# A change to a kernel

A Trainium2 kernel in raw Bass. Each change is traced through the code before it is run; then its result is given, and at the end why.

## The kernel

This version passes the check below. Parts that the changes do not touch are left out, as marked.

~~~python
from contextlib import ExitStack
import concourse.bass as bass
from concourse import mybir
F32 = mybir.dt.float32
I32 = mybir.dt.int32
U32 = mybir.dt.uint32
F16 = mybir.dt.float16
ALU = mybir.AluOpType
ACT = mybir.ActivationFunctionType
AX_X = mybir.AxisListType.X
P = 128
EPS = 1e-5
NODE_BLOCK = 125
RUN = 5
WINDOWS = 125
HOT_WINDOWS = 4
STEPS = 25
FIRST_GROUP = 2
HIDDEN = 24
SHARP = 21
FULL = 24
STATE_TOL = 2.0 ** -18
RSQRT_GUESS = 0x5F3759DF
def kernel_body(nc, x, src, dst, dst_src, w_gnn, b_gnn, U_i, V_i, b_i, U_c, V_c, b_c, U_o, V_o, b_o, out):
    N, D = x.shape
# ... lines 26 to 28 left out
    HH = H // P
    CHUNKS = N // STEPS
    NB = NODE_BLOCK
    BLOCKS = N // NB
# ... lines 33 to 40 left out
    WIN_ROWS = CHUNKS
    KEYS = RUN * BLOCKS
    OUTS = -(-WINDOWS // HOT_WINDOWS)
    GROUPS = WIN_BATCHES * OUTS
    KEYS_WIDE = GROUPS * HOT_WINDOWS
    LINE = 2 * D + 2
# ... lines 47 to 49 left out
    COLS = [(0, (CHUNKS + 1) // 2), ((CHUNKS + 1) // 2, CHUNKS)]
# ... lines 51 to 65 left out
    with ExitStack() as ctx:
        def sb(name, shape, dt=F32):
            return ctx.enter_context(nc.sbuf_tensor(name, shape, dt))
# ... lines 69 to 95 left out
        before = early(EDGE_ROWS, -(-ROW_PARTS * NW // 2), F16)[:, 0:ROW_PARTS * NW].rearrange("p (q w) -> p q w", q=ROW_PARTS)
# ... lines 97 to 113 left out
        h_start = sb("h_start", [P, HH, CHUNKS])
        C_START = RUN
        c_st = sb("c_st", [P, RUN + 1, HH, CHUNKS])
# ... lines 117 to 124 left out
        line = h_flat[0:NB, 0:BLOCKS * LINE // 2].bitcast(F16).rearrange("p (j f) -> p j f", f=LINE)
# ... lines 126 to 138 left out
        counts_all = sb("counts", [P, RUN, BLOCKS, P], F16)
# ... lines 140 to 148 left out
        open_f = sb("open_f", [1, 1])
        open_i = sb("open_i", [1, 1], I32)
        ones = sb("ones", [P, 1])
        ones16 = sb("ones16", [B_LOW + 1, NB], F16)
        minus_one = sb("minus_one", [NB, NB], F16)
# ... lines 154 to 166 left out
        h16 = sb("h16", [P, 2, HH, CHUNKS], F16)
# ... lines 168 to 176 left out
        z2 = sb("z2", [NB, 2, D])
        TB = 2
        z2T = sb("z2T", [P, 2, 2, DH, TB, NB], F16)
        n_half = COLS[0][1]
        gate = sb("gate", [P, 2, MT, n_half])
        ig = sb("ig", [P, 2, HH, n_half])
        hc = sb("hc", [P, 2, HH, n_half])
        tc = sb("tc", [P, 2, HH, n_half])
# ... lines 185 to 193 stand in the diff
        ps_sum = [bank[0], bank[1]]
        EARLY_SUMS = 8
        def sum_bank(turn):
            return bank[7] if turn == 0 else ps_sum[turn % 2]
        ps_zT = bank[5]
        ps_early = bank[7]
        ps_g = [bank[0], bank[1]]
        ps_x = [bank[2], bank[3]]
        ps_out = [bank[4], bank[6], bank[7]]
        ps_one = bank[5]
# ... lines 204 to 273 left out
        line_hi = sem("line_hi")
        line_left = sem("line_left")
# ... lines 276 to 322 left out
        c_ready = [sem(f"c_ready{i}") for i in range(2)]
        tc_ready = [sem(f"tc_ready{i}") for i in range(2)]
        h_ready = [sem(f"h_ready{i}") for i in range(2)]
# ... lines 326 to 329 left out
        near_ready = sem("near_ready")
        near_ps = sem("near_ps")
# ... lines 332 to 337 left out
        DONE = 3 * STEPS - RUN * FIRST_GROUP
        LAST_ROUND = DONE - STEPS
        POST = DONE - HIDDEN
        def slot_of(t):
            return (t - 1 + RUN * FIRST_GROUP) % STEPS
        def ends_round(t):
            return slot_of(t) == STEPS - 1 and t < DONE
        def c_before(t):
            return C_START if slot_of(t) == 0 else slot_of(t) % RUN
        def c_after(t):
            return C_START if ends_round(t) else (slot_of(t) + 1) % RUN
        def at_gx(t):
            return (t - 1) % STEPS
        def h_before(t):
            return h_start[:, :, :] if slot_of(t) == 0 else h_after(t - 1)
        def h_after(t):
            if ends_round(t):
                return h_start[:, :, :]
            return h_states[:, slot_of(t), :, :]
        def cols_after(t, q):
            c0, c1 = COLS[q]
            return (c0 + 1, min(c1 + 1, CHUNKS)) if ends_round(t) else (c0, c1)
        def h_step(t):
            return h_states[:, bass.ds(t, 1), :, :].rearrange("p t m k -> p (t m) k")
        def out_parts(t, q):
            step = t - LAST_ROUND - (2 if q == 1 else 3)
            parts = [(step, 1 - q)] if step >= 0 else []
# ... lines 365 to 371 stand in the diff
        assert FULL == HIDDEN
        FINISH_AT, NORM_AT, TURN_AT, HIGH_AT, LOW_AT = 36, 55, 53, 54, 63
        GATES_AT, GATES_STEP = 62, 8
# ... lines 375 to 442 left out
        def early_cols(t):
            n = CHUNKS - 1 if ends_round(t) else CHUNKS
            return slice(0, n), slice(CHUNKS - n, CHUNKS)
        def z_by_pool(j):
            return j >= 11 and j % 2 == 1 or j >= 20
# ... lines 448 to 467 stand in the diff
            g, i = divmod(k, OUTS)
            return g * WINDOWS + min(HOT_WINDOWS * i, WINDOWS)
        def early_bank(t, m0):
            return LATE_O if t >= LATE and m0 > 0 else ps_early
        def gates_bank(unit):
            return bank[4] if unit >= PAIRS * UNITS and unit < len(BATCHES) * UNITS and unit % 2 == 0 else bank[6]
# ... lines 474 to 483 left out
        def where_far(eng, general_blocks, rounds, outputs, first=None):
            eng.wait_ge(far_ready, 1)
            with eng.If(eng.value_load(far_i[0:1, 0:1], min_val=0, max_val=1) > 0):
# ... lines 487 to 497 left out
        def _(sp):
# ... lines 499 to 525 left out
            sp.dma_start(h_dram.rearrange("(j p) f -> p j f", p=NB), line).then_inc(line_stored, 16)
# ... lines 527 to 559 left out
        def _(pool):
# ... lines 561 to 573 left out
            nc.gpsimd.memset(ones[:, :], 1.0).then_inc(consts, 1)
# ... lines 575 to 591 left out
            nc.gpsimd.tensor_scalar(minus_one[:, :], ident[0:NB, 0:NB], -1.0, None, ALU.mult).then_inc(later_set, 1)
# ... lines 593 to 607 left out
            nc.gpsimd.memset(line[:, :, 2 * D:LINE], 1.0).then_inc(later_set, 1)
            pool.wait_ge(later_set, LATER)
            def first_norm(j):
                pool.wait_ge(rstd_ready, 1 + [j < j1 for j0, j1 in NORMS].index(True))
                pool.wait_ge(zT_ps, j - 3)
                nc.gpsimd.tensor_scalar(z[:, j % 4, :], x_sb[:, j, :], rstd[:, j:j + 1], shift[:, j:j + 1],
                                        ALU.mult, ALU.add).then_inc(z_pool, 1)
# ... lines 615 to 618 left out
            pool.wait_ge(edges_ps, len(TURN_KEYS))
# ... lines 620 to 624 left out
            def root(turn, j):
                y, t, v = rstd[:, j:j + 1], newton[:, j:j + 1], var_eps[:, j:j + 1]
                def link(ins):
                    roots[0] += 1
                    ins.then_inc(root_seq, 1)
                    pool.wait_ge(root_seq, roots[0])
# ... lines 631 to 637 left out
            def early_old_part(t):
# ... lines 639 to 644 left out
                nc.gpsimd.tensor_tensor(hc_w, h_start[:, :, :] if t >= SHARP else h16[:, 0, :, :], c_st[:, c_before(t), :, :], ALU.mult).then_inc(e_hc, 1)
            for turn in range(BLOCKS - 1):
                if turn == 3:
                    pool.wait_ge(edges_ps, len(KEY_ROUNDS))
                    nc.gpsimd.memset(c_st[:, :, :, :], 0.0).then_inc(e_start, 1)
# ... lines 650 to 656 left out
            def low_part(q, h, seen):
                c0, c1 = COLS[q]
                pool.wait_ge(h_ready[q], seen)
                pool.wait_ge(hi_ready[q], seen)
                nc.gpsimd.tensor_tensor(h16[:, 1, :, c0:c1], h[:, :, c0:c1], h16[:, 0, :, c0:c1],
                                        ALU.subtract).then_inc(lo_ready[q], 1)
# ... lines 663 to 667 left out
            for t in range(HIDDEN + 1, DONE + 1):
                n = t - HIDDEN
                for q in range(2):
                    if n - 1 + q > 0:
                        pool.wait_ge(c_ready[1 - q], n - 1 + q)
                    if n > 1:
                        pool.wait_ge(h_ready[q], n - 1)
# ... lines 675 to 696 left out
            def run_round(done, starts):
                pool.wait_ge(start_ready, starts)
                pool.sem_inc(waits_passed)
                def step(seen, before, after, c):
# ... lines 701 to 713 left out
        def _(act):
            act.dma_start(w_sb[:, 0:DH * D].rearrange("p (d h) -> p d h", d=DH),
                          w_gnn.rearrange("(a p) h -> p a h", p=P)).then_inc(w_in, 16)
            with nc.allow_non_contiguous_dma("bias to every partition"):
                act.dma_start(w_sb[:, DH * D:(DH + 1) * D], b_gnn.partition_broadcast(P)).then_inc(w_in, 16)
# ... lines 719 to 737 left out
            def line_high(t):
                act.wait_ge(line_ps, t + 1)
                nc.scalar.activation(line[:, t, D:2 * D], bank[t % 2][0:NB, 0:D], ACT.Copy).then_inc(line_hi, 1)
            def line_low(t):
                act.wait_ge(line_left, lows_act(t))
                nc.scalar.activation(line[:, t, 0:D], bank[t % 2][0:NB, 0:D], ACT.Copy).then_inc(line_low_act, 1)
# ... lines 744 to 762 left out
            nc.scalar.activation(sd[0:1, 0:1], ones[0:1, 0:1], ACT.Sqrt).then_inc(table_set, 1)
            act.wait_ge(scales_ready, 1)
            nc.scalar.activation(W16[:, 0, :, :], w_sb[:, 0:DH * D].rearrange("p (d h) -> p d h", d=DH), ACT.Copy,
                                 scale=w_scale[:, 0:1]).then_inc(w_hi, 1)
            nc.scalar.activation(b16[:, :], w_sb[0:B_LOW + 1, DH * D:(DH + 1) * D], ACT.Copy,
# ... lines 768 to 779 stand in the diff
                if j < BLOCKS:
                    act.wait_ge(zT_ps, j + 1)
                    if j >= 3:
                        act.wait_ge(line_ps, j - 2)
                    nc.scalar.activation(zT[:, j % 3, 0, :, :],
                                         bank[5 + j % 2][:, 0:DH * NB].rearrange("p (d n) -> p d n", d=DH),
                                         ACT.Copy).then_inc(zT_hi, 1)
                if j in TURN_KEYS:
# ... lines 788 to 797 stand in the diff
                if tile == 0:
                    act.wait_ge(gx_scales_ready, 4)
                    act.reg_load(gx_factor, gx_scale[0:1, 0:1].bitcast(I32))
                act.wait_ge(gx_ps, tile // 2 + 1)
                for half in range(2):
                    m = tile % MT
                    nc.scalar.activation(
                        gx[:, at:at + n, m, :],
                        gates_bank(tile // 2)[:, half * TB * NB:half * TB * NB + n * NB].rearrange(
# ... lines 807 to 830 left out
            def early_tanh(t):
# ... lines 832 to 835 left out
                nc.scalar.activation(tc_w[:, :, of], c_st[:, c_after(t), :, to], ACT.Tanh, scale=0.5).then_inc(e_tc, 1)
            UV_HIGH = (56, 62, 68, 74, 80, 86)
            for w in range(PLACES_END):
# ... lines 839 to 842 left out
                if w == 97:
                    act.wait_ge(unscales_ready, 3)
                    act.reg_load(gate_scale, w_unscale[0:1, 2:3].bitcast(I32))
                    nc.scalar.activation(tc[0:1, 0, 0, 0:1], ones[0:1, 0:1], ACT.Tanh).then_inc(table_set, 1)
# ... lines 847 to 904 left out
            def cell_tanh(q, turn, c, c0, c1):
                act.wait_ge(c_ready[q], turn)
# ... lines 907 to 977 left out
        def _(pe):
            pe.wait_ge(col_set, 1)
            for k in range(ROW_PARTS):
                pe.wait_ge(before_ready, k + 1)
                for b in range(WIN_BATCHES):
                    mm = nc.tensor.matmul(bank[7][0:WIN_ROWS, b:b + 1], before[:, k, b * WIN_ROWS:(b + 1) * WIN_ROWS],
                                          ones_col[0:EDGE_ROWS, 0:1], start=(k + b == 0), stop=(k == ROW_PARTS - 1),
                                          skip_group_check=True)
            mm.then_inc(before_ps, 1)
# ... lines 987 to 990 left out
            def turn_tops(n0, n1, to, times):
                pe.wait_ge(w_max_ready, times)
                for n in range(n0, n1):
                    mm = nc.tensor.transpose(to[0:1, (n - n0) * P:(n - n0 + 1) * P], w_max[:, n:n + 1], ident[:, :])
                mm.then_inc(w_max_turned, 1)
# ... lines 996 to 1005 left out
            def turn_keys(n):
# ... lines 1007 to 1012 left out
                for b in range(b0, b1):
                    for a in (PART, KEY):
                        mm = nc.tensor.transpose(edges_at(a, b), edge_columns(a, b), ident[:, :])
                mm.then_inc(edges_ps, 1)
# ... lines 1017 to 1025 left out
                                 start=True, stop=True).then_inc(count_ps, 1)
            def sums(turn, s):
                of = counts[turn // RUN % 2][:, turn % RUN, s, :]
                nc.tensor.matmul(sum_bank(turn)[:, 0:D + 1], of, line[:, s, D:2 * D + 1],
# ... lines 1030 to 1036 stand in the diff
                    else:
                        pe.wait_ge(z_ready, j + 1 - zs_pool(j))
                    if j >= 2:
                        pe.wait_ge(zT_ready, j - 1)
                    for d in range(DH):
                        mm = nc.tensor.transpose(bank[5 + j % 2][:, d * NB:(d + 1) * NB],
                                                 z[:, j % 4, d * P:(d + 1) * P], ident[0:NB, 0:NB])
                    mm.then_inc(zT_ps, 1)
# ... lines 1045 to 1052 stand in the diff
                        pe.wait_ge(w_split, 1)
                        pe.wait_ge(b_split, 1)
                    if t >= 2 and low_by_dve(t - 2):
                        pe.wait_ge(line_low_dve, lows_dve(t - 2))
                    elif t >= 2:
                        pe.wait_ge(line_low_act, lows_act(t - 2))
                    nc.tensor.matmul(bank[t % 2][0:NB, 0:D], ones16[:, :], b16[:, :], start=True, stop=False)
                    parts = [(d, w_part, z_part) for w_part, z_part in PRODUCTS for d in range(DH)]
                    for n, (d, w_part, z_part) in enumerate(parts):
# ... lines 1062 to 1077 stand in the diff
                    pe.wait_ge(line_low_act, lows_act(EARLY_SUMS - 1))
                    pe.wait_ge(line_low_dve, lows_dve(EARLY_SUMS - 1))
                    for s in range(EARLY_SUMS):
                        sums(0, s)
            def turn_z2(t):
# ... lines 1083 to 1085 left out
                for d in range(DH):
                    mm = nc.tensor.transpose(ps_zT[:, d * NB:(d + 1) * NB], z2[:, t % 2, d * P:(d + 1) * P],
                                             ident[0:NB, 0:NB])
                mm.then_inc(z2T_ps, 1)
            tile = 0
            def gates_x(n_blocks, buf, turned):
# ... lines 1092 to 1098 left out
                if at_unit == PAIRS * UNITS + 1:
                    pe.wait_ge(counted, GROUPS_S * OUTS)
                at_bank = gates_bank(at_unit)
                for n, (w_part, z_part) in enumerate(PRODUCTS):
                    if z_part == 1:
                        pe.wait_ge(z2T_ready, turned)
                    for half in range(2):
                        m = (tile + half) % MT
                        for d in range(DH):
                            mm = nc.tensor.matmul(at_bank[:, half * TB * NB:half * TB * NB + n_blocks * NB],
# ... lines 1109 to 1111 left out
                                                  skip_group_check=True)
                tile += 2
                mm.then_inc(gx_ps, 1)
            def early_products(t, m0, m1):
# ... lines 1116 to 1125 left out
                for v_part, h_part in parts:
                    mm = early_product(early_bank(t, m0), m0, m1, v_part, h_part)
                if not whole_ig:
                    mm.then_inc(e_ps, 1)
            def early_product(to, m0, m1, v_part, h_part):
                for m in range(m0, m1):
                    for d in range(HH):
                        mm = nc.tensor.matmul(to[:, (m - m0) * CHUNKS:(m - m0 + 1) * CHUNKS],
# ... lines 1134 to 1139 left out
            def set_bits(have=()):
                for q, (c0, c1) in enumerate(COLS):
                    for to, m in ((ps_g[q], 2 * HH), (ps_x[q], HH)):
                        if any(to is b for b in have):
                            continue
                        mm = nc.tensor.matmul(to[:, 0:m * (c1 - c0)], V16[:, 0, 0, 0:P],
                                              V16[:, 0, 0, 0:m * (c1 - c0)], start=True, stop=True)
                mm.then_inc(bits_set, 1)
            for w in range(PLACES_END):
# ... lines 1149 to 1156 left out
                if w == 108:
                    pe.wait_ge(keys_ready, WIN_BATCHES)
                    pe.wait_ge(uv_hi, 6)
                    nc.tensor.matmul(ps_early[:, 0:2 * HH * CHUNKS], V16[:, 0, 0, 0:P],
                                     V16[:, 0, 0, 0:2 * HH * CHUNKS], start=True, stop=True).then_inc(bits_early, 1)
                if w == BITS_LATE:
                    pe.wait_ge(counted, GROUPS_S * OUTS)
                    nc.tensor.matmul(LATE_O[:, 0:HH * CHUNKS], V16[:, 0, 0, 0:P],
                                     V16[:, 0, 0, 0:HH * CHUNKS], start=True, stop=True).then_inc(bits_late, 1)
# ... lines 1166 to 1179 left out
                if 0 <= t < BLOCKS and (t > 0 or s >= EARLY_SUMS):
# ... lines 1181 to 1183 left out
                    if s == 0:
                        if t % RUN == 0:
                            pe.wait_ge(counted, (t // RUN + 1) * OUTS)
# ... lines 1187 to 1190 left out
                    mm = sums(t, s)
                    if s == BLOCKS - 1:
                        mm.then_inc(sum_ps, 1)
# ... lines 1194 to 1199 left out
            def multiply(q, m0, m1, to, part, last):
# ... lines 1201 to 1203 left out
                for m in range(m0, m1):
                    for d in range(HH):
                        mm = nc.tensor.matmul(
# ... lines 1207 to 1229 left out
            def turn_out(step, d, states):
                n = outs[0]
                outs[0] += 1
                for q in range(2):
                    pe.wait_ge(h_ready[q], states)
                if n >= len(ps_out):
                    pe.wait_ge(out_ready, n - len(ps_out) + 1)
                nc.tensor.transpose(ps_out[n % len(ps_out)][0:CHUNKS, 0:P], h_states[:, step, d, :], ident[:, :]
                                    ).then_inc(hT_ready, 1)
            for t in range(HIDDEN + 1, DONE + 1):
                n = t - HIDDEN
                for q in range(2):
# ... lines 1242 to 1250 stand in the diff
                bank_sum = ps_sum[turn_block % 2]
                pe.wait_ge(x1_ready, turn_block - 1)
                run = j // G_RUN * G_RUN
                def one(e, b):
# ... lines 1255 to 1262 left out
                    nc.tensor.matmul(bank_sum[:, 0:D + 1], g_hot[:, b, :], g_rows[:, b, D:2 * D + 1],
                                     start=first, stop=False, skip_group_check=True)
                    nc.tensor.matmul(bank_sum[:, 0:D], g_hot[:, b, :], g_rows[:, b, 0:D],
                                     start=False, stop=last, skip_group_check=True).then_inc(g_used, 1)
                tiles_of(pe, one)
                pe.wait_ge(g_used, (j + 1) * EDGE_COLS)
                nc.tensor.matmul(ps_count[0][0:1, 0:1], covered[:, :], ones[:, 0:1], start=True, stop=True
# ... lines 1270 to 1278 left out
            def run_round(done, starts):
                def step(seen, turn):
# ... lines 1281 to 1292 left out
        def _(dve):
            seq = [0]
            linked = [dve_seq]
            def counted_op(ins):
                ins.then_inc(linked[0], 1)
                seq[0] += 1
            def settle():
                dve.wait_ge(linked[0], seq[0])
            def link(ins):
                counted_op(ins)
                settle()
# ... lines 1304 to 1323 left out
            def chunk_stats(j0, j1):
                for j in range(j0, j1):
                    if j % X_CHUNK == 0:
                        dve.wait_ge(x_in[j // X_CHUNK], 16 * len(SPLIT))
                    nc.vector.bn_stats(stats[:, j, :], x_sb[:, j, :]).then_inc(stats_ready, 1)
# ... lines 1329 to 1356 left out
            def scales(n0, n1, scale_to, of, times):
# ... lines 1358 to 1360 left out
                nc.vector.tensor_scalar(w_unscale[:, n0:n1].bitcast(I32), w_exp[:, n0:n1], -float(scale_to << 23), None,
                                        ALU.add).then_inc(unscales_ready, 1)
                nc.vector.tensor_scalar(w_scale[:, n0:n1].bitcast(I32), w_exp[:, n0:n1], -1.0,
                                        float((127 + 127 + scale_to) << 23), ALU.mult, ALU.add).then_inc(scales_ready, 1)
# ... lines 1365 to 1376 left out
            def split_weights():
                dve.wait_ge(w_hi, 1)
                nc.vector.scalar_tensor_tensor(out=W16[:, 1, :, :],
                                               in0=w_sb[:, 0:DH * D].rearrange("p (d h) -> p d h", d=DH),
                                               scalar=w_scale[:, 0:1], in1=W16[:, 0, :, :], op0=ALU.mult,
                                               op1=ALU.subtract).then_inc(w_split, 1)
                low = slice(B_LOW, B_LOW + 1)
                dve.wait_ge(b_hi, 1)
                nc.vector.scalar_tensor_tensor(out=b16[low, :], in0=w_sb[low, DH * D:(DH + 1) * D],
                                               scalar=w_scale[low, 0:1], in1=b16[low, :], op0=ALU.mult,
                                               op1=ALU.subtract).then_inc(b_split, 1)
            def window_starts(n):
                b0, b1 = KEY_ROUNDS[n]
                for b in range(b0, b1):
                    dve.wait_ge(win_rows_in[b], 16)
                    counted_op(nc.vector.scalar_tensor_tensor(
                        out=win_rows_f[:, b, :], in0=win_rows[:, b, :], scalar=col_thr[:, b:b + 1],
                        in1=ones[0:WIN_ROWS, 0:1].to_broadcast([WIN_ROWS, ROW_LEN]), op0=ALU.is_lt, op1=ALU.mult,
                        accum_out=in_row[:, b:b + 1]))
# ... lines 1396 to 1400 left out
            def edge_places(n):
# ... lines 1402 to 1414 left out
                nc.vector.scalar_tensor_tensor(out=key, in0=key, scalar=float(STEPS), in1=of_src,
                                               op0=ALU.mult, op1=ALU.add).then_inc(edges_placed, 1)
            def one_hots(k):
                if k % OUTS == 0:
                    dve.wait_ge(keys_ready, k // OUTS + 1)
                if k >= RING:
                    dve.wait_ge(count_ps, windows_of(k - RING + 1))
                pairs = kp[:, k, :, :].rearrange("p a (h g) -> p (a h) g", g=2)
                of = [P, HOT_WINDOWS, KEYS, 2]
                nc.vector.tensor_tensor(hots[:, k % RING, :, :, 0:KEYS, :].rearrange("p a h n g -> p (a h) n g"),
                                        iota[:, 0:KEYS, :].unsqueeze(1).to_broadcast(of),
                                        pairs.unsqueeze(2).to_broadcast(of), ALU.is_equal).then_inc(hot_ready, 1)
# ... lines 1427 to 1430 left out
            nc.vector.tensor_scalar(row_i, rows_ps, 1.0, 0.0, ALU.subtract, ALU.max).then_inc(rows_known, 1)
            counted_op(nc.vector.tensor_scalar(row_f, rows_ps, 1.0, 0.0, ALU.subtract, ALU.max))
            largest(0, 1)
            chunk_stats(0, 2)
            dve.wait_ge(consts, CONSTS)
            top(0, 1, bank[4], 1)
            chunk_stats(2, 3)
            scales(0, 1, 6, bank[4], 1)
            chunk_stats(3, 5)
            chunk_to_root(0)
            chunk_stats(5, 7)
# ... lines 1442 to 1444 left out
            def zT_low(t):
                dve.wait_ge(zT_hi, t + 1)
                nc.vector.tensor_tensor(zT[:, t % 3, 1, :, :],
                                        bank[5 + t % 2][:, 0:DH * NB].rearrange("p (d n) -> p d n", d=DH),
                                        zT[:, t % 3, 0, :, :], ALU.subtract).then_inc(zT_ready, 1)
            def line_low(t):
                dve.wait_ge(line_hi, t + 1)
                nc.vector.tensor_tensor(line[:, t, 0:D], bank[t % 2][0:NB, 0:D], line[:, t, D:2 * D],
                                        ALU.subtract).then_inc(line_low_dve, 1)
            def uv_extreme(n, w):
# ... lines 1455 to 1465 stand in the diff
                    window_starts(1)
                    chunk_to_root(1)
                if j == 2:
                    chunk_deviation(1)
                    window_starts(2)
                if j == 3:
                    chunk_stats(10, 13)
                if j in PLACE_KEYS:
                    edge_places(PLACE_KEYS.index(j))
# ... lines 1475 to 1494 stand in the diff
                    dve.wait_ge(scales_ready, 1)
                dve.wait_ge(sum_ps, turn + 1)
                number = sum_bank(turn)[0:NB, D:D + 1]
                link(nc.vector.tensor_scalar(inv[:, :], number, 1.0, w_scale[0:NB, 0:1], ALU.max, ALU.mult))
                link(nc.vector.reciprocal(inv[:, :], inv[:, :]))
                nc.vector.scalar_tensor_tensor(out=x_sb[:, j, :], in0=sum_bank(turn)[0:NB, 0:D], scalar=inv[:, 0:1],
                                               in1=x_sb[:, j, :], op0=ALU.mult, op1=ALU.add).then_inc(x1_ready, 1)
                dve.wait_ge(x1_ready, turn + 1)
                link(nc.vector.bn_stats(stats[:, j, :], x_sb[:, j, :]))
                link(nc.vector.bn_aggr(mv[:, j, :], stats[:, j, :]))
                link(to_root(j, j + 1))
                nc.vector.tensor_scalar(rstd[:, j:j + 1].bitcast(I32), var_eps[:, j:j + 1].bitcast(I32), -0.5,
                                        float(RSQRT_GUESS), ALU.mult, ALU.add).then_inc(guess_ready, 1)
            def last_root(j):
                y, t, v = rstd[:, j:j + 1], newton[:, j:j + 1], var_eps[:, j:j + 1]
                dve.wait_ge(guess_ready, BLOCKS)
                for three in (3.0, 12.0):
                    link(nc.vector.tensor_scalar(t, y, v, y, ALU.mult, ALU.mult))
                    link(nc.vector.tensor_scalar(y, t, -three, y, ALU.add, ALU.mult))
                link(nc.vector.tensor_scalar(t, y, v, y, ALU.mult, ALU.mult))
                link(nc.vector.tensor_scalar(t, t, -0.5 / 4096.0, 1.5 / 16.0, ALU.mult, ALU.add))
                dve.wait_ge(root_ready, BLOCKS - 1)
                nc.vector.tensor_tensor(y, y, t, ALU.mult).then_inc(root_ready, 1)
            def second_norm(j, turn):
# ... lines 1519 to 1523 left out
                nc.vector.tensor_scalar(z2[:, turn % 2, :], x_sb[:, j, :], mv[:, j, 0:1], rstd[:, j:j + 1],
                                        ALU.subtract, ALU.mult).then_inc(z2_ready, 1)
            def second_low(turn, buf, pos):
                dve.wait_ge(z2T_hi, turn + 1)
                nc.vector.tensor_tensor(z2T[:, buf, 1, :, pos, :],
                                        ps_zT[:, 0:DH * NB].rearrange("p (d n) -> p d n", d=DH),
                                        z2T[:, buf, 0, :, pos, :], ALU.subtract).then_inc(z2T_ready, 1)
            def count_covered():
# ... lines 1532 to 1537 left out
                nc.vector.tensor_reduce(covered[:, :], inside, AX_X, ALU.add).then_inc(covered_ready, 1)
# ... lines 1539 to 1545 left out
            def early_cell(t):
# ... lines 1547 to 1553 left out
                nc.vector.scalar_tensor_tensor(out=c_st[:, c_after(t), :, to], in0=hc_w[:, :, of], scalar=0.5,
                                               in1=ig_w[:, :, of], op0=ALU.mult, op1=ALU.add).then_inc(e_c, 1)
# ... lines 1556 to 1567 left out
            def early_exact(t):
# ... lines 1569 to 1571 left out
                nc.vector.scalar_tensor_tensor(out=to, in0=gate_w[:, 2 * HH:MT, :], scalar=1.0, in1=tc_w,
                                               op0=ALU.add, op1=ALU.mult).then_inc(e_h, 1)
# ... lines 1574 to 1577 left out
                nc.vector.tensor_tensor(h16[:, 1, :, :], to, h16[:, 0, :, :], ALU.subtract).then_inc(e_lo, 1)
            UV_LOW = {64: 0, 71: 1, 77: 2, 128: 3, 152: 4, 165: 5}
            for w in range(PLACES_END):
# ... lines 1581 to 1595 left out
                if w in UV_LOW:
# ... lines 1597 to 1599 left out
                    nc.vector.scalar_tensor_tensor(out=w16[:, 1, :, m * H:(m + 1) * H], in0=w_from[:, :, m, :],
                                                   scalar=uv_scale(m, u),
                                                   in1=w16[:, 0, :, m * H:(m + 1) * H], op0=ALU.mult,
                                                   op1=ALU.subtract).then_inc(uv_split, 1)
# ... lines 1604 to 1619 left out
            def cell(q, turn, c, c0, c1):
                dve.wait_ge(ig_ready[q], turn)
                nc.vector.scalar_tensor_tensor(out=c_st[:, c, :, c0:c1], in0=hc[:, q, :, 0:c1 - c0], scalar=0.5,
                                               in1=ig[:, q, :, 0:c1 - c0], op0=ALU.mult, op1=ALU.add
                                               ).then_inc(c_ready[q], 1)
# ... lines 1625 to 1627 left out
            def state_next(q, t):
# ... lines 1629 to 1632 left out
                if t == DONE:
                    nc.vector.sem_inc(hi_ready[q], 1)
                    state(q, h[:, :, c0:c1], n).then_inc(h_ready[q], 1)
                    return
                if not ends_round(t):
                    state(q, h16[:, 0, :, c0:c1], n).then_inc(hi_ready[q], 1)
                    state(q, h[:, :, c0:c1], n).then_inc(h_ready[q], 1)
# ... lines 1640 to 1650 left out
                if q == 0:
                    nc.vector.sem_inc(h_ready[0], 1)
                else:
                    state(1, h[:, :, c0:c1], n).then_inc(h_ready[1], 1)
            def state_low(q, t):
                c0, c1 = COLS[q]
                dve.wait_ge(h_ready[q], t - HIDDEN)
                dve.wait_ge(hi_ready[q], t - HIDDEN)
                nc.vector.tensor_tensor(h16[:, 1, :, c0:c1], h_after(t)[:, :, c0:c1], h16[:, 0, :, c0:c1],
                                        ALU.subtract).then_inc(lo_ready[q], 1)
            edges_set = [0]
# ... lines 1662 to 1672 stand in the diff
                outs[0] += 1
                dve.wait_ge(hT_ready, n + 1)
                cols = slice(d * P, (d + 1) * P)
                nc.vector.scalar_tensor_tensor(out=x_sb[:, step, cols], in0=ps_out[n % len(ps_out)][0:CHUNKS, 0:P],
                                               scalar=0.5, in1=x_sb[:, step, cols], op0=ALU.mult, op1=ALU.add
                                               ).then_inc(out_ready, 1)
            dve.wait_ge(sum_ps, BLOCKS)
            link(nc.vector.memset(h_start[:, :, 0:1], 0.0))
            for q in range(2):
                nc.vector.sem_inc(lo_ready[q], 1)
            for t in range(HIDDEN + 1, DONE + 1):
                n = t - HIDDEN
                def cell_after(q):
                    cell(q, n, c_after(t), *cols_after(t, q))
                if t == LAST_ROUND + 2:
                    dve.wait_ge(x1_stored, 16 * GROUPS_S)
                for q in range(2):
                    new_part(q, n)
                    if q == 0 and n > 1:
                        state_low(1, t - 1)
                    elif q == 1 and t < DONE:
# ... lines 1694 to 1723 stand in the diff
            def general_block(j):
                link(nc.vector.tensor_scalar(g_rel, g_key, -float(j * P), None, ALU.add))
                def one(e, b):
# ... lines 1727 to 1738 left out
            def general_blocks():
# ... lines 1740 to 1742 left out
                for of, row_length in ((g_src, NB), (g_dst, P)):
                    link(nc.vector.tensor_copy(g_rel, of))
# ... lines 1745 to 1755 left out
                nc.vector.memset(c_st[:, :, :, :], 0.0).then_inc(starts_zero, 1)
                dve.wait_ge(starts_zero, 2)
                linked[0], seq[0] = dve_seq, chain
            def run_round(done, starts):
                for q in range(2):
                    dve.wait_ge(h_ready[q], done + starts - 1)
                dve.wait_ge(lo_ready[0], done + starts - 1)
                last = h_states[:, STEPS - 1, :, :]
                for q, (c0, c1) in enumerate(COLS):
                    k0 = max(c0, 1)
                    nc.vector.tensor_copy(h_start[:, :, k0:c1], last[:, :, k0 - 1:c1 - 1]).then_inc(h_ready[q], 1)
                nc.vector.tensor_copy(c_st[:, C_START, :, 1:CHUNKS], c_st[:, STEPS % RUN, :, 0:CHUNKS - 1]
                                      ).then_inc(start_ready, 1)
                for q, (c0, c1) in enumerate(COLS):
                    dve.wait_ge(h_ready[q], done + starts)
# ... lines 1771 to 1774 left out
                def step(q, turn, h, c):
# ... lines 1776 to 1780 left out
                    state(q, h[:, :, c0:c1], c1 - c0).then_inc(h_ready[q], 1)
# ... lines 1782 to 1788 left out
            def outputs():
                for q in range(2):
                    dve.wait_ge(h_ready[q], POST + CHUNKS * (STEPS + 1))
# ... lines 1792 to 1817 left out
~~~

## The check

Each version is built for the chip and then run in the instruction-level simulator with its race detector on. The run must end, and the outputs must be finite and agree with the reference within bounds. A version can fail by a data race, a semaphore race, a deadlock, NaN or inf, wrong values, a read of memory that it has not written, or a refusal by the build. The simulator fills memory that was never written with NaN and refuses most reads of bytes that still belong to an earlier tile. The race detector takes semaphore waits and drains, with what follows from them, as order. Queue order serves between TensorE's matmuls and transposes, except in the row-tile case below; on another engine it does not order a compute instruction's write after an earlier compute instruction's read, whatever the distance. It also counts as data races, when nothing orders them, two engines on one PSUM bank and 32-partition quadrant, reads included; two matmuls from different row tiles of one tiling mode into one bank and quadrant; and two Pool instructions in which different Q7 cores both read or both write the same 16 partitions, the cores being counted from each operand's start partition. A wait on an engine's compute instruction covers its earlier compute instructions. Most reads of SBUF or PSUM bytes last written under another tensor's name are refused, padding included.

## Change 1, to the kernel above

~~~diff
--- before.py
+++ after.py
@@ -185,9 +185,10 @@
         def whole(t, m):
             return t[:, :, :, :].rearrange("p q m k -> p (q m k)")[:, 0:m * CHUNKS].rearrange("p (m k) -> p m k", m=m)
         gate_w, ig_w, hc_w, tc_w = whole(gate, MT), whole(ig, HH), whole(hc, HH), whole(tc, HH)
-        gap = counts_all[:, :, :, :].rearrange("p r t n -> p (r t n)")[:, 0:4 * HH * (CHUNKS - 1)].bitcast(F32).rearrange(
-            "p (a m k) -> p a m k", a=2, m=HH)
-        near = sb("near", [P, 1])
+        NEAR_TESTS = 6
+        near_hits = counts_all[:, :, :, :].rearrange("p r t n -> p (r t n)")[:, 0:2 * NEAR_TESTS * HH * (CHUNKS - 1)].bitcast(
+            F32).rearrange("p (a m k) -> p a m k", a=NEAR_TESTS, m=HH)
+        near = sb("near", [P, NEAR_TESTS])
         far_i = sb("far_i", [1, 1], I32)
         bank = [ps(f"bank{i}", [P, 512]) for i in range(8)]
         ps_count = [bank[2], bank[3], bank[4]]
@@ -365,7 +366,6 @@
             if (t, q) == (DONE, 1):
                 parts += [(STEPS - 2, 1), (STEPS - 1, 0), (STEPS - 1, 1)]
             return parts
-        LAST_OUTS = (1, 1)
         OUT_ALL = [(step, d) for step in range(STEPS) for d in range(HH)]
         PRODUCTS = [(0, 0), (1, 0), (0, 1)]
         SUM_AFTER = 4
@@ -448,20 +448,26 @@
         def zs_pool(j):
             return sum(z_by_pool(u) for u in range(j + 1))
         def low_by_dve(t):
-            return t >= BLOCKS - 4
+            return t >= CATCH_UP - 2
         def lows_dve(t):
             return sum(low_by_dve(u) for u in range(t + 1))
         def lows_act(t):
             return t + 1 - lows_dve(t)
-        PLACE_KEYS, TURN_KEYS = (4, 8), (5, 11)
+        PLACE_KEYS, TURN_KEYS = (4, 12), (5, 14)
         HOTS_FROM, HOTS_LATER = 6, 3
         WARM_TOPS, WARM_FIRST, WARM_EACH = 8, 21, 1
         HOTS_AHEAD = 3
         FIRST_HOTS = OUTS + HOTS_AHEAD
-        HOTS_OF = [0] * HOTS_FROM + [2, 2, 1, 2, 1, 1, 1] + [2] * 11 + [0]
+        HOTS_OF = [0] * HOTS_FROM + [2, 1, 1, 1, 2, 2, 1] + [2] * 11 + [0]
         assert len(HOTS_OF) == BLOCKS and sum(HOTS_OF) == OUTS
         def first_hots(j):
             return range(sum(HOTS_OF[:max(0, min(j, BLOCKS))]), sum(HOTS_OF[:max(0, min(j + 1, BLOCKS))]))
+        CATCH_UP = 20
+        LINES_END = BLOCKS + 2
+        def lines_at(j):
+            if j < CATCH_UP:
+                return range(max(0, j - 2), max(0, j - 1))
+            return range(j - 2 if j == CATCH_UP else j - 1, min(j, BLOCKS))
         def first_counts(j):
             return first_hots(j - HOTS_LATER)
         def windows_of(k):
@@ -768,12 +774,12 @@
                                  scale=w_scale[0:B_LOW + 1, 0:1]).then_inc(b_hi, 1)
             deviation(0)
             first_norm(0)
-            for j in range(BLOCKS + 3):
+            for j in range(LINES_END):
                 if j == 3:
                     deviation(1)
                 if j == 7:
                     deviation(2)
-                if j == 13:
+                if j == 11:
                     deviation(3)
                 if j + 1 < BLOCKS and not z_by_pool(j + 1):
                     first_norm(j + 1)
@@ -788,10 +794,11 @@
                     copy_keys(TURN_KEYS.index(j))
                 for k in first_counts(j):
                     counts_out(windows_of(k + 1) - 1)
-                if 0 <= j - 3 and not low_by_dve(j - 3):
-                    line_low(j - 3)
-                if 0 <= j - 2 < BLOCKS:
-                    line_high(j - 2)
+                for t in lines_at(j - 1):
+                    if not low_by_dve(t):
+                        line_low(t)
+                for t in lines_at(j):
+                    line_high(t)
             tile = 0
             def gates_out(at, n):
                 nonlocal tile
@@ -1030,7 +1037,7 @@
                                  start=(s == 0), stop=False, skip_group_check=True)
                 return nc.tensor.matmul(sum_bank(turn)[:, 0:D], of, line[:, s, 0:D],
                                         start=False, stop=(s == BLOCKS - 1), skip_group_check=True)
-            for j in range(BLOCKS + 3):
+            for j in range(LINES_END):
                 if j < BLOCKS:
                     if z_by_pool(j):
                         pe.wait_ge(z_pool, zs_pool(j))
@@ -1045,8 +1052,7 @@
                 for k in first_counts(j):
                     for w in range(windows_of(k), windows_of(k + 1)):
                         count(w)
-                t = j - 2
-                if 0 <= t < BLOCKS:
+                for t in lines_at(j):
                     pe.wait_ge(zT_ready, t + 1)
                     if t == 0:
                         pe.wait_ge(later_set, 4)
@@ -1062,16 +1068,16 @@
                         mm = nc.tensor.matmul(bank[t % 2][0:NB, 0:D], zT[:, t % 3, z_part, d, :],
                                               W16[:, w_part, d, :], start=False, stop=(n == len(parts) - 1))
                     mm.then_inc(line_ps, 1)
-                t = j - 3
-                if t >= 0 and not low_by_dve(t):
-                    pe.wait_ge(line_hi, t + 1)
-                    nc.tensor.matmul(bank[t % 2][0:NB, 0:D], minus_one[:, :], line[:, t, D:2 * D], start=False,
-                                     stop=True, skip_group_check=True).then_inc(line_left, 1)
+                for t in lines_at(j - 1):
+                    if not low_by_dve(t):
+                        pe.wait_ge(line_hi, t + 1)
+                        nc.tensor.matmul(bank[t % 2][0:NB, 0:D], minus_one[:, :], line[:, t, D:2 * D], start=False,
+                                         stop=True, skip_group_check=True).then_inc(line_left, 1)
                 if j in TURN_KEYS:
                     turn_keys(TURN_KEYS.index(j))
                 if j < HOTS_FROM + HOTS_LATER:
                     keep_busy(WARM_EACH)
-                if j == BLOCKS + 2:
+                if j == LINES_END - 1:
                     pe.wait_ge(counted, OUTS)
                     pe.wait_ge(keys_ready, KEY_ROUNDS[len(TURN_KEYS) - 1][1])
                     pe.wait_ge(later_set, LATER)
@@ -1242,9 +1248,11 @@
                     full_products(q, n, n - 1, n)
                     for step, d in out_parts(t, q):
                         if (step, d) == (STEPS - 1, 1):
-                            pe.wait_ge(near_ready, 1)
-                            nc.tensor.matmul(ps_one[0:1, 0:1], near[:, :], ones[:, 0:1], start=True, stop=True
-                                             ).then_inc(near_ps, 1)
+                            for a in range(NEAR_TESTS):
+                                pe.wait_ge(near_ready, a + 1)
+                                mm = nc.tensor.matmul(ps_one[0:1, 0:1], near[:, a:a + 1], ones[:, 0:1],
+                                                      start=(a == 0), stop=(a == NEAR_TESTS - 1))
+                            mm.then_inc(near_ps, 1)
                         turn_out(step, d, LAST_ROUND + step + 1 - HIDDEN)
             def general_block(j):
                 turn_block = BLOCKS + j
@@ -1455,11 +1463,12 @@
                 if n == 1:
                     dve.wait_ge(weights_in, 16 * 9)
                 extreme(n, w[:, :, :, :].rearrange("p d n h -> p (d n h)"))
-            for j in range(BLOCKS + 3):
+            for j in range(LINES_END):
                 if j < BLOCKS:
                     zT_low(j)
-                if j >= 3 and low_by_dve(j - 3):
-                    line_low(j - 3)
+                for t in lines_at(j - 1):
+                    if low_by_dve(t):
+                        line_low(t)
                 if j == 0:
                     chunk_stats(7, 10)
                 if j == 1:
@@ -1475,20 +1484,26 @@
                 if j == 5:
                     chunk_stats(13, 15)
                     chunk_to_root(2)
+                if j == 6:
+                    chunk_stats(15, 16)
                 if j == 7:
                     chunk_deviation(2)
-                if 9 <= j < 12:
-                    chunk_stats(15 + 3 * (j - 9), 18 + 3 * (j - 9))
-                if j == 12:
-                    chunk_stats(24, 25)
+                    chunk_stats(16, 18)
+                if j == 8:
+                    chunk_stats(18, 22)
+                if j == 9:
+                    chunk_stats(22, 25)
+                if j == 10:
                     chunk_to_root(3)
-                if j == 13:
+                if j == 11:
                     chunk_deviation(3)
                 for k in first_hots(j):
                     one_hots(k)
                 if j == 16:
                     uv_extreme(1, U_sb)
-            for k in range(OUTS, FIRST_HOTS):
+                if j == BLOCKS:
+                    one_hots(OUTS)
+            for k in range(OUTS + 1, FIRST_HOTS):
                 one_hots(k)
             def finish(j, turn):
                 if turn == 0:
@@ -1662,11 +1677,22 @@
             def counted_edge(ins):
                 ins.then_inc(edge_set, 1)
                 edges_set[0] += 1
-            def cell_gap():
+            near_tests = [0]
+            def test_near(new, old, k0, k1, bound):
+                a = near_tests[0]
+                near_tests[0] += 1
+                nc.vector.scalar_tensor_tensor(out=near_hits[:, a, :, 0:k1 - k0], in0=new[:, :, k0:k1], scalar=bound,
+                                               in1=old[:, :, k0 + 1:k1 + 1], op0=ALU.add,
+                                               op1=ALU.is_le if bound < 0 else ALU.is_ge, accum_out=near[:, a:a + 1]
+                                               ).then_inc(near_ready, 1)
+            def test_cells(half, bound):
+                dve.wait_ge(c_ready[half], POST)
+                test_near(c_st[:, c_after(DONE), :, :], c_st[:, C_START, :, :], COLS[half][0],
+                          min(COLS[half][1], CHUNKS - 1), bound)
+            def test_states(bound):
                 for half in range(2):
-                    dve.wait_ge(c_ready[half], POST)
-                counted_op(nc.vector.tensor_tensor(gap[:, 1, :, :], c_st[:, c_after(DONE), :, 0:CHUNKS - 1],
-                                                   c_st[:, C_START, :, 1:CHUNKS], ALU.subtract))
+                    dve.wait_ge(h_ready[half], POST)
+                test_near(h_after(DONE), h_start, 0, CHUNKS - 1, bound)
             outs = [0]
             def add_out(step, d):
                 n = outs[0]
@@ -1694,30 +1720,25 @@
                         state_low(0, t)
                     cell_after(q)
                     if (t, q) == (DONE, 1):
-                        cell_gap()
+                        test_cells(1, -STATE_TOL)
+                        test_cells(1, STATE_TOL)
                     else:
-                        for step, d in out_parts(t, q)[:LAST_OUTS[q]]:
+                        for step, d in out_parts(t, q)[:1]:
                             add_out(step, d)
+                    if (t, q) == (DONE, 0):
+                        test_cells(0, -STATE_TOL)
                     state_next(q, t)
                 if n == 1:
                     dve.wait_ge(covered_ps, 1)
                     link(nc.vector.tensor_scalar(open_f[:, :], ps_one[0:1, 0:1], float(E), None, ALU.not_equal))
                     link(nc.vector.tensor_copy(open_i[:, :], open_f[:, :]))
-            settle()
-            counted_op(nc.vector.tensor_tensor(gap[:, 1, :, :], gap[:, 1, :, :], gap[:, 1, :, :], ALU.mult))
-            for q in range(2):
-                dve.wait_ge(h_ready[q], POST)
-            link(nc.vector.tensor_tensor(gap[:, 0, :, :], h_after(DONE)[:, :, 0:CHUNKS - 1],
-                                         h_start[:, :, 1:CHUNKS], ALU.subtract))
-            link(nc.vector.tensor_tensor(gap[:, 0, :, :], gap[:, 0, :, :], gap[:, 0, :, :], ALU.mult))
-            gap_all = gap[:, :, :, :].rearrange("p a m k -> p (a m k)")
-            nc.vector.scalar_tensor_tensor(out=gap_all, in0=gap_all, scalar=STATE_TOL ** 2,
-                                           in1=ones[:, 0:1].to_broadcast([P, 2 * HH * (CHUNKS - 1)]), op0=ALU.is_le,
-                                           op1=ALU.mult, accum_out=near[:, :]).then_inc(near_ready, 1)
+            test_cells(0, STATE_TOL)
+            test_states(-STATE_TOL)
+            test_states(STATE_TOL)
             for d in range(HH):
                 add_out(STEPS - 2, d)
             dve.wait_ge(near_ps, 1)
-            nc.vector.tensor_scalar(far_i[:, :], ps_one[0:1, 0:1], float(P * 2 * HH * (CHUNKS - 1)), open_f[:, :],
+            nc.vector.tensor_scalar(far_i[:, :], ps_one[0:1, 0:1], float(P * 4 * HH * (CHUNKS - 1)), open_f[:, :],
                                     ALU.is_lt, ALU.max).then_inc(far_ready, 1)
             for d in range(HH):
                 add_out(STEPS - 1, d)
~~~

### Trace

1. The diff in order.
 - `gap` becomes `near_hits`, an F32 view of `counts_all` with six sections; `near` widens to [P, 6].
 - `LAST_OUTS` goes.
 - `low_by_dve` moves to `t >= CATCH_UP - 2`; `PLACE_KEYS`, `TURN_KEYS` and `HOTS_OF` change; `CATCH_UP`, `LINES_END` and `lines_at` are new.
 - ACT line loop: `LINES_END` trips, `deviation(3)` at 11, `line_low` over `lines_at(j - 1)`, then `line_high` over `lines_at(j)`.
 - PE line loop: line products over `lines_at(j)`, then the `minus_one` products over `lines_at(j - 1)`; banks 0 and 1; `line_ps`, `line_left`.
 - PE near sum: six accumulating matmuls into `ps_one`, gated by `near_ready`.
 - DVE line loop: statistics move, `line_low` over `lines_at(j - 1)`, `one_hots(OUTS)` moves inside.
 - DVE near tests: `test_near`, `test_cells` and `test_states` replace `cell_gap` and the squared gap; the `far_i` threshold doubles.

2. Constants. `assert len(HOTS_OF) == BLOCKS`: 6 + 7 + 11 + 1 = 25, so BLOCKS is 25, agreeing with 25 steps of CHUNKS = 125 and blocks of 125. OUTS is ceil(125/4) = 32; the new list sums to 10 + 22 = 32. The assertion holds.

3. `lines_at` by hand, with `CATCH_UP` = 20.
 - j = 0, 1: empty. j = 2: [0]. j = 3: [1]. j = 10: [8]. j = 18: [16]. j = 19: [17].
 - j = 20: range(18, 20) = [18, 19].
 - j = 21: [20]. j = 24: [23]. j = 25: [24]. j = 26: range(25, 25), empty.
 `LINES_END` is 27, so trip 26 still handles the low of line 24 through `lines_at(25)`. Every line appears once and the total of 25 is right.

4. Do the zT slots and transpose banks keep pace? On PE at j = 20 the transposes wait `zT_ready >= 19`. Line 18 wants `zT_ready >= 19` and line 19 wants 20. DVE's `zT_low(19)` is on its trip 19 and needs `zT_hi >= 20`, which ACT gives on its trip 19 after waiting `line_ps >= 17`, that is lines 0 to 16, all issued by PE trip 18. Slots `19 % 3` and `18 % 3` differ from slot `20 % 3`, whose former user is line 17, waited for by `line_ps >= 18` on ACT trip 20. No fault in this chain.

5. Do the line banks keep pace? Each line waits for the low part of line t - 2, since both use `bank[t % 2]`:
 `elif t >= 2: pe.wait_ge(line_low_act, lows_act(t - 2))`.
 A middle trip, j = 10, t = 8: line 6 must have its low. PE issues the `minus_one` product for line 6 at trip j with `lines_at(j - 1)` = [6], which is trip 9. It is earlier on the queue; ACT's `line_low(6)` is also on trip 9. Fine.
 The last ordinary trip, j = 19, t = 17: the low of 15 comes from trip 18. Fine.

6. Trip 20 on PE holds lines 18 and 19 in one loop. Line 18 waits for the low of 16; `lines_at(18)` = [16], so its `minus_one` product was on trip 19. That closes.
 Line 19 waits for the low of 17. `low_by_dve(17)` is `17 >= 18`, false, so the wait is `line_low_act >= lows_act(17)` = 17 + 1 - 0 = 18. The increment comes from ACT:
 `act.wait_ge(line_left, lows_act(t))` then `.then_inc(line_low_act, 1)`.
 For t = 17 that needs `line_left >= 18`. `line_left` is raised by PE, in `for t in lines_at(j - 1)`, once per line not given to DVE. Lines 0 to 16 are on PE trips 3 to 19, seventeen increments. The eighteenth is line 17, with `lines_at(19)` = [17], on PE trip 20.

7. Could that eighteenth increment come before line 19's wait? On PE trip 20 the loop `for t in lines_at(j):` stands first, with the waits and products of lines 18 and 19; `for t in lines_at(j - 1):` follows at the same indentation. The wait for line 19 is on PE's own stream, so nothing behind it is reached. The Trainium skill's architecture page says each engine has its own instruction stream and synchronizes only through semaphores; no other engine can issue this matmul.
 ACT trip 20 reaches `line_low(17)` and stops at `line_left >= 18` with the value 17. `line_low_act` stays at 17. PE waits for 18, ACT waits for PE: a two-engine cycle, independent of timing.

8. Might DVE cover line 17 instead? Its loop tests `if low_by_dve(t)` for `lines_at(j - 1)`; at j = 20 t = 17 is false there, and it would raise `line_low_dve` anyway. The first DVE low is line 18, on trip 21. The former order had one line per trip, with line t at trip t + 2 and the `minus_one` of t - 2 at trip t + 1, so the cycle did not exist; pulling line 19 forward one trip closes it. Printed code contains no other increment of `line_left` or `line_low_act`.

9. Moved statistics, briefly. The ranges 13–15, 15–16, 16–18, 18–22 and 22–25 cover chunks 13 to 24 before `chunk_to_root(3)` at j = 10 and `chunk_deviation(3)` at j = 11; ACT's `deviation(3)` is likewise at 11. Its body is left out, so its waits cannot be traced.

10. Near tests. The view takes 2·6·2·124 = 2976 half-words of `counts_all`'s 5·25·128 = 16000. The calls in order are cells(0, -), cells(1, -), cells(1, +), cells(0, +), states(-), states(+): six, columns 0 to 5 of `near`. Each pair of signs gives two hits per cell and per state, so the full count is P·4·HH·(CHUNKS - 1), as the threshold says. Column ranges 0..63 and 63..124 read old columns 1..64 and 64..125, in bounds. PE waits `near_ready >= a + 1` for column a, each column fully written by one accumulating instruction, and the accumulation starts at a = 0. This closes on printed lines, and `far_i` waits `near_ps`.

11. Ranking. The near test and the hot schedule show no failure on the printed lines. The cycle of steps 6 and 7 is met early, in the line loop, and holds on every schedule: PE at line 19 waiting for `line_low_act` 18, ACT waiting for `line_left` 18, whose increment stands behind PE's own wait. The forecast is that the run stops there without ending.

Verdict before the run: it deadlocks (chance of passing: 3 in 100).

### Result

The version deadlocked.

~~~text
DeadlockException: Deadlock detected!
simulate(): machine quiescent with 48 timeline(s) still parked — deadlock:
  core 0 I-17118: parked on SemWait { wait: SyncWait { sync_type: semaphore, id: 163, ant_name: Some("zT_hi"), wait_mode: sem_ge_imm, wait_value: Some(22), wait_reg: None }, receive_overhead_ns: 7 }
  core 0 I-274: parked on SemWait { wait: SyncWait { sync_type: semaphore, id: 165, ant_name: Some("line_ps"), wait_mode: sem_ge_imm, wait_value: Some(25), wait_reg: None }, receive_overhead_ns: 35 }
[cut]
~~~

## Trying a fix

Steps 6 and 7 found it. ACT, stopped at `line_low(17)` on trip 20, has raised `zT_hi` to 21, so DVE's `zT_low(21)` waits for 22; `line_ps` ends at 19, short of 25. The message is cut there. Giving line 17's low to DVE frees line 19.

~~~diff
--- before.py
+++ after.py
@@ -449,5 +449,5 @@
             return sum(z_by_pool(u) for u in range(j + 1))
         def low_by_dve(t):
-            return t >= CATCH_UP - 2
+            return t >= CATCH_UP - 3
         def lows_dve(t):
             return sum(low_by_dve(u) for u in range(t + 1))
~~~

Line 19 now waits for `line_low_dve` 1. DVE gives it on trip 20 after `zT_low(20)` and `line_hi` 18, and PE's trip-20 transposes and ACT's trip 19 supply these without line 19. Line 20 waits for count 2, on DVE trip 21, which also closes. All counts follow `lows_act` and `lows_dve`. The remaining risk is a second fault in the left-out waits around the moved keys and statistics, or in the near tests. Chance of passing: 85 in 100.

The patched version passed the check.

The pass confirms that line 17's low was the fault; the patched version was not run on a chip. The try leaves out one supplier: `line_hi` 18 comes from ACT's trip 19, but `zT_hi` 21 comes from ACT's copy on trip 20, which waits for `zT_ps` 21 and `line_ps` 18 and so does not need line 19 either. The patch cures the cycle and keeps the double trip 20. It gives up one `minus_one` product and one ACT low: DVE takes eight lows, lines 17 to 24, in place of seven. The near tests, first reached here, and the moved statistics passed along with it, but neither was tested alone. No other place needs the change.

## Why change 1 failed

An engine must not wait for a result whose producers need a later instruction of its own stream. The rule comes from the code's semaphores and from the Trainium skill's statement, in its architecture page, that each engine has its own instruction stream.

Before the change, each trip held at most one line, so the `minus_one` product for line t - 2, where ACT took that line's low, stood one trip ahead of line t. From line 20 on, DVE's lows protect the order in the failing version too. A chip would hang as well (not run).

The trace in hindsight. The forecast was right, and steps 6 and 7 decided it. Step 10's count of 2976 uses HH = 2, whose value is not printed, so that size rests on an inference; step 9 leaves `deviation(3)` open because its body is left out. The near tests are not reached by the failing run, while the moved statistics of trips 6 to 11 are, since DVE is parked in trip 21. The patched version differs only in `low_by_dve`, and its pass settles both for the simulator.

To carry over. When a change moves a wait forward in an engine's stream, as by making one loop trip do two items of a pipeline, check whether the producer chain of the awaited result needs an instruction that now stands behind the wait on the same engine.
